# A change to a kernel

A Trainium2 kernel in Tile for eight cores. Each change is traced through the code before it is run; then its result is given, and at the end why.

## The inputs

From the reference program:

~~~python
kernel_name = 'mk_early_fusion_d2_tok_img256_r4_f450c7'
~~~

The reference program's inputs, by name, type and shape, before any split over the cores:

~~~text
x: bfloat16 [8, 64, 128, 64]
txt: bfloat16 [8, 32, 64]
L0_tok_W: bfloat16 [64, 1152]
L0_attn_w_qkv: bfloat16 [64, 192]
L0_attn_b_qkv: bfloat16 [192]
L0_attn_w_out: bfloat16 [64, 64]
L0_attn_b_out: bfloat16 [64]
L0_ffn_gate_w: bfloat16 [64, 16]
L0_ffn_gate_b: bfloat16 [16]
L0_ffn_w1: bfloat16 [16, 64, 128]
L0_ffn_b1: bfloat16 [16, 128]
L0_ffn_w2: bfloat16 [16, 128, 64]
L0_ffn_b2: bfloat16 [16, 64]
L0_ffn_gamma: bfloat16 [64]
L0_ffn_beta: bfloat16 [64]
L1_attn_E: bfloat16 [64, 256]
L1_attn_Dx: bfloat16 [256, 64]
L1_attn_Dy: bfloat16 [256, 64]
L1_ffn_Wg: bfloat16 [8, 64]
L1_ffn_bg: bfloat16 [8]
L1_ffn_W1: bfloat16 [8, 256, 64]
L1_ffn_b1: bfloat16 [8, 256]
L1_ffn_W2: bfloat16 [8, 64, 256]
L1_ffn_b2: bfloat16 [8, 64]
~~~

## The kernel

This version passes the check below. Lines that stand in the diff are not repeated here, as marked.

~~~python
import numpy as np
import ml_dtypes
from concourse import mybir
import concourse.bass as bass
F32 = mybir.dt.float32
BF16 = mybir.dt.bfloat16
ACT = mybir.ActivationFunctionType
ALU = mybir.AluOpType
# ... lines 9 to 14 stand in the diff
def kernel(tc, ins, outs):
    nc = tc.nc
    out = outs[0]
    bfnp = ml_dtypes.bfloat16
    t = np.arange(16)[None, :]
    f = np.arange(9)[:, None]
    dft = np.concatenate([np.cos(2 * np.pi * t * f / 16) / 4, -np.sin(2 * np.pi * t * f / 16) / 4], 0)
    hi = dft.astype(bfnp).astype(np.float32)
    lo = (dft - hi)
# ... lines 24 to 33 stand in the diff
    from contextlib import ExitStack
    with ExitStack() as es:
        cp = es.enter_context(tc.tile_pool(name="const", bufs=1))
        wp = es.enter_context(tc.tile_pool(name="work", bufs=2))
        pp = es.enter_context(tc.tile_pool(name="pexp", bufs=3))
# ... lines 39 to 47 stand in the diff
        wsrc = ins["L0_tok_W"].rearrange("o (r c) -> r o c", c=64)
        nc.sync.dma_start(out=wl[0:18], in_=wsrc)
        nc.scalar.dma_start(out=wl[18:36], in_=wsrc)
        dftt = cp.tile([36, 16], BF16, name="dftt")
        nc.gpsimd.dma_start(out=dftt[:], in_=c_dft[:, :])
        X = cp.tile([128, 17, 4, 64], BF16, name="X")
        xs = x[0].rearrange("c (s tp j) v -> tp c s (j v)", tp=2, j=4)
        for q in range(2):
            for tp in range(2):
                eng = nc.sync if tp == 0 else nc.scalar
                eng.dma_start(out=X[tp * 64:(tp + 1) * 64, q * 8:(q + 1) * 8].rearrange("p s j v -> p s (j v)"), in_=xs[tp, :, q * 8:(q + 1) * 8])
        for tp in range(2):
            nc.gpsimd.dma_start(out=X[tp * 64:(tp + 1) * 64, 16], in_=x[0, :, 127:128, :].to_broadcast([64, 4, 64]))
        idf = cp.tile([128, 128], F32, name="idf")
        nc.gpsimd.dma_start(out=idf[:], in_=c_idf[:, :])
        idb = cp.tile([128, 128], BF16, name="idb")
        nc.sync.dma_start(out=idb[:], in_=c_idb[:, :])
        wqkv = cp.tile([65, 192], BF16, name="wqkv")
        nc.sync.dma_start(out=wqkv[0:64], in_=ins["L0_attn_w_qkv"][:, :])
        nc.sync.dma_start(out=wqkv[64:65], in_=ins["L0_attn_b_qkv"][None, :])
        txb = cp.tile([32, 64], BF16, name="txb")
        nc.sync.dma_start(out=txb[:], in_=ins["txt"][0])
        wo = cp.tile([65, 64], BF16, name="wo")
        nc.sync.dma_start(out=wo[0:64], in_=ins["L0_attn_w_out"][:, :])
        nc.sync.dma_start(out=wo[64:65], in_=ins["L0_attn_b_out"][None, :])
        gw0 = cp.tile([65, 16], BF16, name="gw0")
        nc.sync.dma_start(out=gw0[0:64], in_=ins["L0_ffn_gate_w"][:, :])
        nc.sync.dma_start(out=gw0[64:65], in_=ins["L0_ffn_gate_b"][None, :])
        w1a = cp.tile([65, 16, 128], BF16, name="w1a")
        nc.gpsimd.dma_start(out=w1a[0:64], in_=ins["L0_ffn_w1"].rearrange("e h f -> h e f"))
        nc.gpsimd.dma_start(out=w1a[64:65], in_=ins["L0_ffn_b1"][None, :, :])
        w2a = cp.tile([128, 16, 64], BF16, name="w2a")
        nc.gpsimd.dma_start(out=w2a[:], in_=ins["L0_ffn_w2"].rearrange("e f h -> f e h"))
        b2a = cp.tile([16, 64], BF16, name="b2a")
        nc.sync.dma_start(out=b2a[:], in_=ins["L0_ffn_b2"][:, :])
        gb = cp.tile([128, 2, 64], BF16, name="gb")
        nc.sync.dma_start(out=gb[:, 0], in_=ins["L0_ffn_gamma"][:].partition_broadcast(128))
        nc.sync.dma_start(out=gb[:, 1], in_=ins["L0_ffn_beta"][:].partition_broadcast(128))
        Er = cp.tile([64, 256], BF16, name="Er")
        nc.sync.dma_start(out=Er[:], in_=ins["L1_attn_E"][:, :])
        cen = cp.tile([64, 64], BF16, name="cen")
        nc.sync.dma_start(out=cen[:], in_=c_cen[:, :])
# ... lines 90 to 97 stand in the diff
        nc.sync.dma_start(out=gw1[64:65], in_=ins["L1_ffn_bg"][None, :])
        W1r = cp.tile([128, 16, 64], BF16, name="W1r")
        nc.gpsimd.dma_start(out=W1r[:], in_=ins["L1_ffn_W1"].rearrange("e (k p) d -> p (e k) d", p=128))
        W2r = cp.tile([64, 8, 256], BF16, name="W2r")
        nc.gpsimd.dma_start(out=W2r[:], in_=ins["L1_ffn_W2"].rearrange("e d h -> d e h"))
        w1b = cp.tile([65, 16, 128], BF16, name="w1b")
        nc.sync.dma_start(out=w1b[64:65], in_=ins["L1_ffn_b1"].rearrange("e (k p) -> (e k) p", p=128)[None, :, :])
        b2b = cp.tile([8, 64], BF16, name="b2b")
        nc.sync.dma_start(out=b2b[:], in_=ins["L1_ffn_b2"][:, :])
        epst = cp.tile([128, 4], F32, name="epst")
        nc.vector.memset(epst[:, 0:1], EPS)
        nc.vector.memset(epst[:, 1:2], EPS * EPS)
        onesb = cp.tile([128, 128], BF16, name="onesb")
        nc.vector.memset(onesb[:], 1.0)
        o64 = cp.tile([64, 1], BF16, name="o64")
# ... lines 113 to 247 stand in the diff
            nc.scalar.activation(pe_[:, :, 0:N], sc[:, :, 0:N], ACT.Exp, scale=0.125)
# ... lines 249 to 272 stand in the diff
            for it in range(nt):
                nc.tensor.matmul(p[0:P, it], lhsT=xT[:, it * P:(it + 1) * P], rhs=gw[:], start=True, stop=True, skip_group_check=True)
            lg = wp.tile([128, nt, E], F32, name="lg" + nm)
            nc.vector.tensor_copy(lg[0:P], p[0:P])
            mx = wp.tile([128, nt, 8], F32, name="mx" + nm)
# ... lines 278 to 395 stand in the diff
                for k in range(2):
                    nc.tensor.matmul(pq[0:P, it, 0:64], lhsT=yy[:, k, it * P:(it + 1) * P], rhs=ET[:, k], start=(k == 0), stop=(k == 1), skip_group_check=True)
# ... lines 398 to 435 stand in the diff
~~~

## The check

Each version is built for the chip and then run in the instruction-level simulator with its race detector on. The run must end, and the outputs must be finite and agree with the reference within bounds. A version can fail by a data race, a semaphore race, a deadlock, NaN or inf, wrong values, a read of memory that it has not written, or a refusal by the build. The simulator fills memory that was never written with NaN and refuses most reads of bytes that still belong to an earlier tile. Tile gives a tile its slot at its first write; tiles of one tag take their slots in the order in which the code first writes them, while other ready work may be reordered; a deadlock over slots is found when the kernel is built. The race detector takes semaphore waits and drains, with what follows from them, as order. Queue order serves between TensorE's matmuls and transposes, except in the row-tile case below; on another engine it does not order a compute instruction's write after an earlier compute instruction's read, whatever the distance. It also counts as data races, when nothing orders them, two engines on one PSUM bank and 32-partition quadrant, reads included; two matmuls from different row tiles of one tiling mode into one bank and quadrant; and two Pool instructions in which different Q7 cores both read or both write the same 16 partitions, the cores being counted from each operand's start partition. A wait on an engine's compute instruction covers its earlier compute instructions. Most reads of SBUF or PSUM bytes last written under another tensor's name are refused, padding included.

## Change 1, to the kernel above

~~~diff
--- before.py
+++ after.py
@@ -9,6 +9,7 @@
 EPS = 1e-5
 T = 1056
 NT = 9
+SAFE = 87.5
 def input_shard_spec():
     b8 = (("core_a", "core_b", "hbm"), None, None)
     return {"x": b8 + (None,), "txt": b8}
@@ -24,10 +25,14 @@
     dft2 = np.concatenate([hi, lo], 0)
     dft2 = dft2.reshape(36, 2, 2, 4).transpose(0, 2, 1, 3).reshape(36, 16).astype(bfnp)
     s_ = np.arange(128)[:, None]
-    tau = np.arange(T)[None, :]
+    tau = np.arange(256)[None, :]
     m0 = np.where(tau > s_, 0.97 ** (np.maximum(tau - 1 - s_, 0).astype(np.float64)), 0.0).astype(bfnp)
     c_dft = nc.inline_tensor(np.ascontiguousarray(dft2), name="c_dft")
     c_mask = nc.inline_tensor(np.ascontiguousarray(m0), name="c_mask")
+    dct = np.broadcast_to(0.97 ** np.arange(256, dtype=np.float64), (128, 256)).astype(bfnp)
+    dcs = (0.97 ** (255 - np.arange(256, dtype=np.float64))).reshape(2, 128).T.astype(np.float32)
+    c_dct = nc.inline_tensor(np.ascontiguousarray(dct), name="c_dct")
+    c_dcs = nc.inline_tensor(np.ascontiguousarray(dcs), name="c_dcs")
     c_idf = nc.inline_tensor(np.eye(128, dtype=np.float32), name="c_idf")
     c_idb = nc.inline_tensor(np.eye(128).astype(bfnp), name="c_idb")
     c_cen = nc.inline_tensor((np.eye(64) - 1.0 / 64).astype(bfnp), name="c_cen")
@@ -39,9 +44,9 @@
         ps = es.enter_context(tc.tile_pool(name="ps", bufs=2, space=bass.MemoryType.PSUM))
         dp = es.enter_context(tc.tile_pool(name="dram", bufs=1, space=bass.MemoryType.DRAM))
         def wk(shape, dt=F32):
-            return ps.tile(shape, dt, tag="wk", name="wk")
-        def acc(shape, dt=F32):
-            return ps.tile(shape, dt, tag="acc", name="acc")
+            return ps.tile(shape, dt, tag="wk", name="wk", bufs=3)
+        def scp(shape=(128, 2, 512), dt=F32):
+            return ps.tile(list(shape), dt, tag="sc", name="sc", bufs=2)
         nc.scalar.preload_act_table_set("natural_log_exp_and_others")
         x = ins["x"]
         wl = cp.tile([36, 64, 64], BF16, name="wl")
@@ -90,8 +95,12 @@
         Dr = cp.tile([128, 4, 64], BF16, name="Dr")
         nc.gpsimd.dma_start(out=Dr[:, 0:2], in_=ins["L1_attn_Dx"].rearrange("(k p) d -> p k d", p=128))
         nc.gpsimd.dma_start(out=Dr[:, 2:4], in_=ins["L1_attn_Dy"].rearrange("(k p) d -> p k d", p=128))
-        mask = cp.tile([128, T], BF16, name="mask")
-        nc.gpsimd.dma_start(out=mask[:], in_=c_mask[:, :])
+        mask = cp.tile([128, 256], BF16, name="mask")
+        nc.sync.dma_start(out=mask[:], in_=c_mask[:, :])
+        dct = cp.tile([128, 256], BF16, name="dct")
+        nc.sync.dma_start(out=dct[:], in_=c_dct[:, :])
+        dcs = cp.tile([128, 2], F32, name="dcs")
+        nc.sync.dma_start(out=dcs[:], in_=c_dcs[:, :])
         wgr = cp.tile([8, 64], BF16, name="wgr")
         nc.sync.dma_start(out=wgr[:], in_=ins["L1_ffn_Wg"][:, :])
         gw1 = cp.tile([65, 8], BF16, name="gw1")
@@ -113,135 +122,189 @@
         nc.vector.memset(o64[:], 1.0 / 64)
         epsr = cp.tile([128, 256], F32, name="epsr")
         nc.gpsimd.memset(epsr[:], 1e-12)
+        negh = cp.tile([128, NT], F32, name="negh")
+        nc.vector.memset(negh[:], -0.5)
+        ring = [cp.tile([65, 256], BF16, name="ring%d" % i) for i in range(6)]
+        for r_ in ring:
+            nc.vector.memset(r_[64:65], 1.0)
+        ring_ctr = [0]
+        def next_ring():
+            ring_ctr[0] += 1
+            return ring[ring_ctr[0] % len(ring)]
+        x1T = cp.tile([65, T], BF16, name="x1T")
+        nc.vector.memset(x1T[64:65], 1.0)
+        wqp = cp.tile([65, 2, 2, 4, 32], BF16, name="wqp")
+        nc.vector.memset(wqp[:], 0.0)
+        nc.vector.memset(wqp[64:65, 1, :, :, 8:9], 1.0)
+        for a in range(2):
+            nc.vector.tensor_copy(wqp[:, a, :, :, 0:8], wqkv[:, a * 64:(a + 1) * 64].rearrange("p (h g d) -> p h g d", h=2, g=4))
+        vA = cp.tile([128, 8, 8, 9], BF16, name="vA")
+        nc.gpsimd.memset(vA[:], 1.0)
+        vX = cp.tile([128, 2, 4, 9], BF16, name="vX")
+        nc.gpsimd.memset(vX[:], 0.0)
+        kX = cp.tile([128, 2, 128], BF16, name="kX")
+        nc.gpsimd.memset(kX[:], 0.0)
+        for g in range(4):
+            nc.gpsimd.memset(vX[32 * g:32 * g + 32, :, g, 8:9], 1.0)
+        wsq = cp.tile([65, 128], BF16, name="wsq")
+        nc.vector.tensor_tensor(wsq[:], wqkv[:, 0:128], wqkv[:, 0:128], ALU.mult)
+        pb = wk([1, 128])
+        nc.tensor.matmul(pb[:], lhsT=onesb[0:65, 0:1], rhs=wsq[:], start=True, stop=True)
+        fb = cp.tile([1, 18], F32, name="fb")
+        nc.vector.tensor_reduce(out=fb[:, 0:16], in_=pb[:].rearrange("p (h d) -> p h d", d=8), axis=mybir.AxisListType.X, op=ALU.add)
+        nc.vector.tensor_tensor(fb[:, 0:8], fb[:, 0:8], fb[:, 8:16], ALU.mult)
+        nc.vector.tensor_reduce(out=fb[:, 16:17], in_=fb[:, 0:8], axis=mybir.AxisListType.X, op=ALU.max)
+        flag = cp.tile([1, 1], mybir.dt.int32, name="flag")
+        nc.vector.tensor_scalar(flag[:], fb[:, 16:17], SAFE, None, ALU.is_gt)
         pw = wk([128, 64, 8])
         for o in range(64):
             for tp in range(2):
                 nc.tensor.matmul(pw[tp * 64:(tp + 1) * 64, o, :], lhsT=wl[:, o, :], rhs=dftt[:, tp * 8:(tp + 1) * 8], start=True, stop=True, skip_group_check=True)
         weff = cp.tile([128, 8, 64], BF16, name="weff")
         nc.vector.tensor_copy(weff[:].rearrange("p k o -> p o k"), pw[:])
-        pe = acc([128, 512])
+        pe = wk([128, 512])
         for k in range(8):
             s, jj = k // 4, k % 4
             for g in range(2):
                 nc.tensor.matmul(pe[g * 64:(g + 1) * 64, :], lhsT=weff[:, k, :], rhs=X[:, s:s + 16, jj, g * 32:(g + 1) * 32], start=(k == 0), stop=(k == 7), skip_group_check=True)
         emb = cp.tile([128, 32, 16], F32, name="emb")
-        nc.vector.tensor_copy(emb[:].rearrange("p v n -> p n v"), pe[:].rearrange("p (n v) -> p n v", n=16))
+        pev = pe[:].rearrange("p (n v) -> p n v", n=16)
+        nc.vector.tensor_copy(emb[:, 0:16].rearrange("p v n -> p n v"), pev[:, :, 0:16])
+        nc.scalar.copy(emb[:, 16:32].rearrange("p v n -> p n v"), pev[:, :, 16:32])
         h = cp.tile([128, NT, 64], F32, name="h")
         pt = wk([128, 4, 2, 64])
         for r in range(4):
             nc.tensor.transpose(pt[:, r].rearrange("p a b -> p (a b)"), emb[:, r * 8:(r + 1) * 8, :].rearrange("p v n -> p (v n)"), idf[:])
-        nc.vector.tensor_copy(h[:, 0:8].rearrange("p (g r) d -> p r g d", g=2), pt[:])
+        nc.vector.tensor_copy(h[:, 0:4], pt[:, :, 0])
+        nc.scalar.copy(h[:, 4:8], pt[:, :, 1])
         nc.vector.memset(h[:, 8], 0.0)
         nc.vector.tensor_copy(h[0:32, 8], txb[:])
         def rsq(dst, src, bias):
             P = src.shape[0]
             nc.scalar.activation(dst, src, ACT.Ln, bias=bias[0:P])
             nc.scalar.activation(dst, dst, ACT.Exp, scale=-0.5)
+        def rsq_pool(dst, src, eps):
+            P, n = src.shape[0], src.shape[1]
+            nc.gpsimd.tensor_scalar(dst, src, eps, 1.0, ALU.add, ALU.mult)
+            nc.gpsimd.tensor_tensor(dst, dst, negh[0:P, 0:n], ALU.pow)
         def stats(src, P, nt, nm):
-            st = wp.tile([128, NT, 6], F32, name="st")
+            st = wp.tile([128, NT, 6], F32, name="st" + nm)
             mv = wp.tile([128, NT, 2], F32, name="mv" + nm)
             for i in range(nt):
                 nc.vector.bn_stats(st[0:P, i], src[0:P, i])
                 nc.vector.bn_aggr(mv[0:P, i], st[0:P, i])
             return mv
-        def ln(src, P, nt, nm):
+        def ln(src, P, nt, nm, act=False, dt=BF16):
             mv = stats(src, P, nt, nm)
             r = wp.tile([128, NT], F32, name="r" + nm)
-            rsq(r[0:P, 0:nt], mv[0:P, 0:nt, 1], epst[:, 0:1])
-            o = wp.tile([128, NT, 64], BF16, name="ln" + nm)
+            if act:
+                rsq(r[0:P, 0:nt], mv[0:P, 0:nt, 1], epst[:, 0:1])
+            else:
+                rsq_pool(r[0:P, 0:nt], mv[0:P, 0:nt, 1], EPS)
+            o = wp.tile([128, NT, 64], dt, name="ln" + nm)
             for i in range(nt):
                 nc.vector.tensor_scalar(o[0:P, i], src[0:P, i], mv[0:P, i, 0:1], r[0:P, i:i + 1], ALU.subtract, ALU.mult)
             return o, mv, r
-        def to_T(src, P, nt, dst, D=64):
+        def to_T(src, P, nt, dst, D=64, eng=None):
             for i0 in range(0, nt, 4):
                 n = min(4, nt - i0)
                 p = wk([128, 1024], BF16)
                 for i in range(n):
                     nc.tensor.transpose(p[0:D, i * P:(i + 1) * P], src[0:P, i0 + i], idb[0:P, 0:P])
-                nc.vector.tensor_copy(dst[:, i0 * P:(i0 + n) * P], p[0:D, 0:n * P])
-        x1, _, _ = ln(h, 128, NT, "1")
-        x1T = cp.tile([65, T], BF16, name="x1T")
-        nc.gpsimd.memset(x1T[64:65], 1.0)
-        to_T(x1, 128, 8, x1T[0:64, 0:1024])
-        to_T(x1[:, 8:9], 32, 1, x1T[0:64, 1024:1056])
-        wqp = cp.tile([65, 2, 2, 4, 32], BF16, name="wqp")
-        nc.gpsimd.memset(wqp[:], 0.0)
-        for a in range(2):
-            nc.gpsimd.tensor_copy(wqp[:, a, :, :, 0:8], wqkv[:, a * 64:(a + 1) * 64].rearrange("p (h g d) -> p h g d", h=2, g=4))
+                (eng or nc.vector.tensor_copy)(dst[:, i0 * P:(i0 + n) * P], p[0:D, 0:n * P])
+        x1 = cp.tile([128, NT, 64], BF16, name="x1")
+        for i0, n, P in ((0, 4, 128), (4, 4, 128), (8, 1, 32)):
+            mv = stats(h[:, i0:i0 + n], P, n, "1_%d" % i0)
+            r = wp.tile([128, NT], F32, name="r1_%d" % i0)
+            rsq(r[0:P, 0:n], mv[0:P, 0:n, 1], epst[:, 0:1])
+            for i in range(n):
+                (nc.gpsimd if i % 2 else nc.vector).tensor_scalar(x1[0:P, i0 + i], h[0:P, i0 + i], mv[0:P, i, 0:1], r[0:P, i:i + 1], ALU.subtract, ALU.mult)
+            to_T(x1[:, i0:i0 + n], P, n, x1T[0:64, i0 * 128:i0 * 128 + n * P], eng=nc.scalar.copy if i0 == 4 else None)
         qT = cp.tile([128, 2, T], BF16, name="qT")
         kT = cp.tile([128, 2, T], BF16, name="kT")
-        spans = [(0, 512), (512, 512), (1024, 32)]
         for a, dst in ((1, kT), (0, qT)):
             for hf in range(2):
-                for (c0, n) in spans:
-                    p = wk([128, 512])
-                    nc.tensor.matmul(p[:, 0:n], lhsT=wqp[:, a, hf].rearrange("p g d -> p (g d)"), rhs=x1T[:, c0:c0 + n], start=True, stop=True)
-                    (nc.vector.tensor_copy if hf else nc.scalar.copy)(dst[:, hf, c0:c0 + n], p[:, 0:n])
-        vA = cp.tile([128, 8, 8, 9], BF16, name="vA")
-        nc.gpsimd.memset(vA[:], 1.0)
+                p = scp()
+                for ci in range(2):
+                    nc.tensor.matmul(p[:, ci], lhsT=wqp[:, a, hf].rearrange("p g d -> p (g d)"), rhs=x1T[:, ci * 512:(ci + 1) * 512], start=True, stop=True)
+                (nc.vector.tensor_copy if hf else nc.scalar.copy)(dst[:, hf, 0:1024], p[:].rearrange("p a b -> p (a b)"))
+        p = wk([128, 2, 2, 32])
+        for a, dst in ((1, kT), (0, qT)):
+            for hf in range(2):
+                nc.tensor.matmul(p[:, a, hf], lhsT=wqp[:, a, hf].rearrange("p g d -> p (g d)"), rhs=x1T[:, 1024:1056], start=True, stop=True, skip_group_check=True)
+        nc.vector.tensor_copy(kT[:, :, 1024:1056], p[:, 1])
+        nc.vector.tensor_copy(qT[:, :, 1024:1056], p[:, 0])
         for half in range(2):
             p = wk([128, 4, 64])
             for i in range(4):
                 m = half * 4 + i
                 nc.tensor.matmul(p[:, i], lhsT=x1T[:, m * 128:(m + 1) * 128], rhs=wqkv[:, 128:192], start=True, stop=True, skip_group_check=True)
             nc.vector.tensor_copy(vA[:, half * 4:half * 4 + 4, :, 0:8].rearrange("p m h d -> p (m h) d"), p[:].rearrange("p m (h d) -> p (m h) d", d=8))
-        vX = cp.tile([128, 2, 4, 9], BF16, name="vX")
-        nc.gpsimd.memset(vX[:], 0.0)
         xrep = cp.tile([65, 4, 32], BF16, name="xrep")
         nc.gpsimd.tensor_copy(xrep[:], x1T[:, None, 1024:1056].to_broadcast([65, 4, 32]))
         p = wk([128, 64])
         nc.tensor.matmul(p[:], lhsT=xrep[:].rearrange("p a b -> p (a b)"), rhs=wqkv[:, 128:192], start=True, stop=True)
-        kX = cp.tile([128, 2, 128], BF16, name="kX")
-        nc.gpsimd.memset(kX[:], 0.0)
         for g in range(4):
             sl = slice(32 * g, 32 * g + 32)
-            nc.gpsimd.memset(vX[sl, :, g, 8:9], 1.0)
             nc.vector.tensor_copy(vX[sl, :, g, 0:8], p[sl].rearrange("p (h g d) -> p h g d", h=2, g=4)[:, :, g])
             nc.gpsimd.tensor_copy(kX[sl, :, 32 * g:32 * g + 32], kT[sl, :, 1024:1056])
-        def wtr(dst, src, P, M, n):
-            i = 0
-            while i < n:
-                c = min(n - i, 1024 // P, 8)
-                p = wk([128, 1024], BF16)
-                for j in range(c):
-                    nc.tensor.transpose(p[0:M, j * P:(j + 1) * P], src(i + j), idb[0:P, 0:P])
-                nc.vector.tensor_copy(dst(i, c), p[0:M, 0:c * P])
-                i += c
+        fv = nc.values_load(flag[0:1, 0:1], engines=(mybir.EngineType.PE, mybir.EngineType.DVE), min_val=0, max_val=1)
+        with tc.If(fv > 0):
+            for it in range(NT):
+                P = min(128, T - it * 128)
+                cs = slice(it * 128, it * 128 + P)
+                M = wp.tile([128, 2, 128], F32, name="Mx")
+                nc.vector.memset(M[:], 0.0)
+                for hf in range(2):
+                    for g in range(4):
+                        sl = slice(32 * g, 32 * g + 8)
+                        p = scp()
+                        p2 = wk([128, 32])
+                        for ci in range(2):
+                            nc.tensor.matmul(p[0:P, ci], lhsT=qT[sl, hf, cs], rhs=kT[sl, hf, ci * 512:(ci + 1) * 512], start=True, stop=True)
+                        nc.tensor.matmul(p2[0:P], lhsT=qT[sl, hf, cs], rhs=kT[sl, hf, 1024:1056], start=True, stop=True)
+                        m1 = wp.tile([128, 2], F32, name="m1")
+                        nc.vector.tensor_reduce(out=m1[0:P, 0:1], in_=p[0:P], axis=mybir.AxisListType.XY, op=ALU.max)
+                        nc.vector.tensor_reduce(out=m1[0:P, 1:2], in_=p2[0:P], axis=mybir.AxisListType.X, op=ALU.max)
+                        nc.vector.tensor_scalar(M[0:P, hf, 32 * g + 8:32 * g + 9], m1[0:P, 0:1], m1[0:P, 1:2], -1.0, ALU.max, ALU.mult)
+                for hf in range(2):
+                    p2 = wk([128, 128])
+                    nc.tensor.transpose(p2[:, 0:P], M[0:P, hf], idf[0:P, 0:P])
+                    nc.vector.tensor_tensor(qT[:, hf, cs], qT[:, hf, cs], p2[:, 0:P], ALU.add)
         DT = cp.tile([64, 4, 128], BF16, name="DT")
         ET = cp.tile([128, 2, 64], BF16, name="ET")
         w2b = cp.tile([128, 16, 64], BF16, name="w2b")
         def prep_weights():
-            wtr(lambda i, c: DT[:, i:i + c].rearrange("p a b -> p (a b)"), lambda i: Dr[:, i], 128, 64, 4)
+            def wtr(dst, src, P, M, n):
+                i = 0
+                while i < n:
+                    c = min(n - i, 1024 // P, 8)
+                    p = wk([128, 1024], BF16)
+                    for j in range(c):
+                        nc.tensor.transpose(p[0:M, j * P:(j + 1) * P], src(i + j), idb[0:P, 0:P])
+                    nc.vector.tensor_copy(dst(i, c), p[0:M, 0:c * P])
+                    i += c
+                    yield
+            yield from wtr(lambda i, c: DT[:, i:i + c].rearrange("p a b -> p (a b)"), lambda i: Dr[:, i], 128, 64, 4)
             p = wk([128, 2, 64])
             for i in range(2):
                 nc.tensor.matmul(p[:, i], lhsT=Er[:, i * 128:(i + 1) * 128], rhs=cen[:], start=True, stop=True, skip_group_check=True)
             nc.vector.tensor_copy(ET[:], p[:])
-            wtr(lambda i, c: gw1[0:64, :], lambda i: wgr[:], 8, 64, 1)
-            wtr(lambda i, c: w1b[0:64, i:i + c].rearrange("p a b -> p (a b)"), lambda i: W1r[:, i], 128, 64, 16)
-            wtr(lambda i, c: w2b[:, i:i + c].rearrange("p a b -> p (a b)"), lambda i: W2r[:, i // 2, (i % 2) * 128:(i % 2 + 1) * 128], 64, 128, 16)
-        blocks = [(256 * b, 128, 2, 2 * b) for b in range(4)]
-        txt_blk = (1024, 32, 1, 8)
-        def attention(blk):
-            t0, P, nt, m0_ = blk
+            yield
+            yield from wtr(lambda i, c: gw1[0:64, :], lambda i: wgr[:], 8, 64, 1)
+            yield from wtr(lambda i, c: w1b[0:64, i:i + c].rearrange("p a b -> p (a b)"), lambda i: W1r[:, i], 128, 64, 16)
+            yield from wtr(lambda i, c: w2b[:, i:i + c].rearrange("p a b -> p (a b)"), lambda i: W2r[:, i // 2, (i % 2) * 128:(i % 2 + 1) * 128], 64, 128, 16)
+        blocks = [(256 * b, 128, 2, 2 * b) for b in range(4)] + [(1024, 32, 1, 8)]
+        TXT = 4
+        def attention(bi):
+            t0, P, nt, m0_ = blocks[bi]
             N = P * nt
-            O = acc([128, nt, 8, 9])
+            O = ps.tile([128, nt, 8, 9], F32, tag="O", name="O", bufs=1)
             first = [True]
             def av(o, l, r, last=False):
                 nc.tensor.matmul(o, lhsT=l, rhs=r, start=first[0], stop=last, skip_group_check=True)
                 first[0] = False
-            def step(groups, items, last):
-                sc = ps.tile([128, 2, 512], F32, tag="sc", name="sc")
-                n = len(items) * N
-                for ii, (hf, jt) in enumerate(items):
-                    for gi, g in enumerate(groups):
-                        nc.tensor.matmul(sc[:, gi, ii * N:(ii + 1) * N], lhsT=kT[32 * g:32 * g + 8, hf, jt * 128:(jt + 1) * 128], rhs=qT[32 * g:32 * g + 8, hf, t0:t0 + N], start=True, stop=True, skip_group_check=True)
-                pe_ = pp.tile([128, 2, 512], BF16, name="pe_")
-                nc.scalar.activation(pe_[:, :, 0:n], sc[:, :, 0:n], ACT.Exp, scale=0.125)
-                for ii, (hf, jt) in enumerate(items):
-                    for gi, g in enumerate(groups):
-                        for it in range(nt):
-                            av(O[0:P, it, hf * 4 + g, :], pe_[:, gi, ii * N + it * P:ii * N + (it + 1) * P], vA[:, jt, hf * 4 + g, :])
-            sc = ps.tile([128, 2, 512], F32, tag="sc", name="sc")
+            sc = scp()
             for hf in range(2):
                 nc.tensor.matmul(sc[:, hf, 0:N], lhsT=kX[:, hf, :], rhs=qT[:, hf, t0:t0 + N], start=True, stop=True, skip_group_check=True)
             pe_ = pp.tile([128, 2, 512], BF16, name="pe_")
@@ -249,24 +312,39 @@
             for hf in range(2):
                 for it in range(nt):
                     av(O[0:P, it, hf * 4:hf * 4 + 4, :], pe_[:, hf, it * P:(it + 1) * P], vX[:, hf])
-            per = 512 // N
+            yield
+            per = min(512 // N, 16)
             allitems = [(hf, jt) for hf in range(2) for jt in range(8)]
             for gp in range(2):
-                for i0 in range(0, 16, min(per, 16)):
-                    step((2 * gp, 2 * gp + 1), allitems[i0:i0 + per], False)
+                groups = (2 * gp, 2 * gp + 1)
+                for i0 in range(0, 16, per):
+                    items = allitems[i0:i0 + per]
+                    sc = scp()
+                    n = len(items) * N
+                    for ii, (hf, jt) in enumerate(items):
+                        for gi, g in enumerate(groups):
+                            nc.tensor.matmul(sc[:, gi, ii * N:(ii + 1) * N], lhsT=kT[32 * g:32 * g + 9, hf, jt * 128:(jt + 1) * 128], rhs=qT[32 * g:32 * g + 9, hf, t0:t0 + N], start=True, stop=True, skip_group_check=True)
+                    pe_ = pp.tile([128, 2, 512], BF16, name="pe_")
+                    nc.scalar.activation(pe_[:, :, 0:n], sc[:, :, 0:n], ACT.Exp, scale=0.125)
+                    for ii, (hf, jt) in enumerate(items):
+                        for gi, g in enumerate(groups):
+                            for it in range(nt):
+                                av(O[0:P, it, hf * 4 + g, :], pe_[:, gi, ii * N + it * P:ii * N + (it + 1) * P], vA[:, jt, hf * 4 + g, :])
+                    yield
             rec = wp.tile([128, nt * 8], F32, name="rec")
             Of = O[:].rearrange("p n h d -> p (n h) d")
             nc.vector.reciprocal(rec[0:P], Of[0:P, :, 8])
             ao = wp.tile([128, nt, 64], BF16, name="ao")
             nc.vector.tensor_tensor(ao[0:P].rearrange("p n (h d) -> p (n h) d", d=8), Of[0:P, :, 0:8], rec[0:P, :, None].to_broadcast([P, nt * 8, 8]), ALU.mult)
-            aoT = wp.tile([65, 256], BF16, name="aoT")
-            nc.gpsimd.memset(aoT[64:65], 1.0)
+            aoT = next_ring()
             to_T(ao, P, nt, aoT[0:64, 0:N])
             p = wk([128, nt, 64])
             for it in range(nt):
                 nc.tensor.matmul(p[0:P, it], lhsT=aoT[:, it * P:(it + 1) * P], rhs=wo[:], start=True, stop=True, skip_group_check=True)
             hb = h[0:P, m0_:m0_ + nt]
             nc.vector.tensor_tensor(hb, hb, p[0:P], ALU.add)
+            yield
+        scr_ctr = [0]
         def gate(xT, P, nt, gw, E, nm):
             N = P * nt
             p = wk([128, nt, E])
@@ -278,118 +356,179 @@
             for it in range(nt):
                 nc.vector.max(mx[0:P, it], lg[0:P, it])
             d = wp.tile([128, nt, E], F32, name="d" + nm)
-            msk = wp.tile([128, nt, E], F32, name="msk" + nm)
             nc.vector.tensor_tensor(d[0:P], lg[0:P], mx[0:P, :, 0:1].to_broadcast([P, nt, E]), ALU.subtract)
-            nc.vector.tensor_tensor(msk[0:P], lg[0:P], mx[0:P, :, 1:2].to_broadcast([P, nt, E]), ALU.is_ge)
             nc.scalar.activation(d[0:P], d[0:P], ACT.Exp)
-            nc.vector.tensor_tensor(d[0:P], d[0:P], msk[0:P], ALU.mult)
-            sm = wp.tile([128, nt], F32, name="sm" + nm)
-            nc.vector.tensor_reduce(out=sm[0:P], in_=d[0:P], axis=mybir.AxisListType.X, op=ALU.add)
-            nc.vector.reciprocal(sm[0:P], sm[0:P])
             c = wp.tile([128, nt, E], BF16, name="c" + nm)
-            nc.vector.tensor_tensor(c[0:P], d[0:P], sm[0:P, :, None].to_broadcast([P, nt, E]), ALU.mult)
+            for it in range(nt):
+                nc.vector.scalar_tensor_tensor(c[0:P, it], lg[0:P, it], mx[0:P, it, 1:2], d[0:P, it], ALU.is_ge, ALU.mult)
             cT = wp.tile([E, 256], BF16, name="cT" + nm)
             to_T(c, P, nt, cT[:, 0:N], D=E)
-            scr = dp.tile([E, N], BF16, name="scr%s%d" % (nm, scr_ctr[0]))
-            scr_ctr[0] += 1
-            nc.sync.dma_start(out=scr[:, :], in_=cT[:, 0:N])
-            cb = wp.tile([128, E, 256], BF16, name="cb" + nm)
-            nc.sync.dma_start(out=cb[:, :, 0:N], in_=scr[:, :].partition_broadcast(128))
-            return cT, cb
-        scr_ctr = [0]
-        def ffn(xT, P, nt, cT, cb, w1, w2, b2, kpe, nm):
+            rs = wp.tile([128, nt], F32, name="rs" + nm)
+            nc.vector.tensor_reduce(out=rs[0:P], in_=c[0:P], axis=mybir.AxisListType.X, op=ALU.add)
+            nc.vector.reciprocal(rs[0:P], rs[0:P])
+            return cT, rs
+        def ffn(xT, P, nt, gw, w1, w2, b2, kpe, nm, tail):
             N = P * nt
-            A = acc([128, nt, 64])
-            for it in range(nt):
-                nc.tensor.matmul(A[0:P, it], lhsT=cT[:, it * P:(it + 1) * P], rhs=b2[:], start=(it == 0), stop=False, skip_group_check=True)
+            E = 16 // kpe
+            cT, rs = gate(xT, P, nt, gw, E, nm)
+            yield
+            hs = wp.tile([128, 16, 256], BF16, name="hs" + nm)
+            if not tail:
+                scr = dp.tile([E, N], BF16, name="scr%s%d" % (nm, scr_ctr[0]))
+                scr_ctr[0] += 1
+                nc.sync.dma_start(out=scr[:, :], in_=cT[:, 0:N])
+                cb = wp.tile([128, E, 256], BF16, name="cb" + nm)
+                nc.sync.dma_start(out=cb[:, :, 0:N], in_=scr[:, :].partition_broadcast(128))
+                yield
+            cbp = None
             for i0 in range(0, 16, 2):
                 p = wk([128, 2, 256])
                 for j in range(2):
                     nc.tensor.matmul(p[:, j, 0:N], lhsT=w1[:, i0 + j], rhs=xT[:, 0:N], start=True, stop=True, skip_group_check=True)
-                hs = wp.tile([128, 2, 256], BF16, name="hs" + nm)
-                cbv = cb[:, i0:i0 + 2, 0:N] if kpe == 1 else cb[:, i0 // 2:i0 // 2 + 1, 0:N].to_broadcast([128, 2, N])
-                nc.vector.scalar_tensor_tensor(hs[:, :, 0:N], p[:, :, 0:N], 0.0, cbv, ALU.max, ALU.mult)
-                for j in range(2):
-                    for it in range(nt):
-                        nc.tensor.matmul(A[0:P, it], lhsT=hs[:, j, it * P:(it + 1) * P], rhs=w2[:, i0 + j], start=False, stop=(i0 == 14 and j == 1), skip_group_check=True)
-            return A
-        def stage_ffn0(blk):
-            t0, P, nt, m0_ = blk
+                if tail:
+                    hr = wp.tile([128, 2, 256], BF16, name="hr" + nm, bufs=4)
+                    nc.scalar.activation(hr[:, :, 0:N], p[:, :, 0:N], ACT.Relu)
+                    if kpe == 1 or i0 % 4 == 0:
+                        cbp = wk([128, 2, 256])
+                        for j in range(2):
+                            e = i0 // kpe + j
+                            nc.tensor.matmul(cbp[:, j, 0:N], lhsT=idb[0:E, e:e + 1].to_broadcast([E, 128]), rhs=cT[:, 0:N], start=True, stop=True, skip_group_check=True)
+                    cbv = cbp[:, :, 0:N] if kpe == 1 else cbp[:, (i0 // 2) % 2:(i0 // 2) % 2 + 1, 0:N].to_broadcast([128, 2, N])
+                    nc.vector.tensor_tensor(hs[:, i0:i0 + 2, 0:N], hr[:, :, 0:N], cbv, ALU.mult)
+                else:
+                    cbv = cb[:, i0:i0 + 2, 0:N] if kpe == 1 else cb[:, i0 // 2:i0 // 2 + 1, 0:N].to_broadcast([128, 2, N])
+                    if i0 % 8 == 6:
+                        hr = wp.tile([128, 2, 256], BF16, name="hr" + nm, bufs=4)
+                        nc.scalar.activation(hr[:, :, 0:N], p[:, :, 0:N], ACT.Relu)
+                        nc.gpsimd.tensor_tensor(hs[:, i0:i0 + 2, 0:N], hr[:, :, 0:N], cbv, ALU.mult)
+                    else:
+                        nc.vector.scalar_tensor_tensor(hs[:, i0:i0 + 2, 0:N], p[:, :, 0:N], 0.0, cbv, ALU.max, ALU.mult)
+                yield
+            A = wk([128, nt, 64])
+            for it in range(nt):
+                nc.tensor.matmul(A[0:P, it], lhsT=cT[:, it * P:(it + 1) * P], rhs=b2[:], start=(it == 0), stop=False, skip_group_check=True)
+            for i in range(16):
+                for it in range(nt):
+                    nc.tensor.matmul(A[0:P, it], lhsT=hs[:, i, it * P:(it + 1) * P], rhs=w2[:, i], start=False, stop=(i == 15), skip_group_check=True)
+            return A, rs
+        def stage_ffn0(bi, tail):
+            t0, P, nt, m0_ = blocks[bi]
             N = P * nt
             hb = h[:, m0_:m0_ + nt]
-            x2, _, _ = ln(hb, P, nt, "2")
-            x2T = wp.tile([65, 256], BF16, name="x2T")
-            nc.gpsimd.memset(x2T[64:65], 1.0)
+            x2, _, _ = ln(hb, P, nt, "2", act=tail)
+            nc.gpsimd.tensor_tensor(hb[0:P], hb[0:P], gb[0:P, 1:2].to_broadcast([P, nt, 64]), ALU.add)
+            x2T = next_ring()
             to_T(x2, P, nt, x2T[0:64, 0:N])
-            cT, cb = gate(x2T, P, nt, gw0, 16, "a")
-            A = ffn(x2T, P, nt, cT, cb, w1a, w2a, b2a, 1, "a")
+            yield
+            A, rs = yield from ffn(x2T, P, nt, gw0, w1a, w2a, b2a, 1, "a", tail)
             y = wp.tile([128, nt, 64], F32, name="y")
-            nc.vector.tensor_tensor(y[0:P], A[0:P], x2[0:P, 0:nt], ALU.add)
-            yn, _, _ = ln(y, P, nt, "y")
-            yg = wp.tile([128, nt, 64], F32, name="yg")
-            nc.gpsimd.tensor_tensor(yg[0:P], yn[0:P, 0:nt], gb[0:P, 0:1].to_broadcast([P, nt, 64]), ALU.mult)
-            nc.gpsimd.tensor_tensor(yg[0:P], yg[0:P], gb[0:P, 1:2].to_broadcast([P, nt, 64]), ALU.add)
-            nc.gpsimd.tensor_tensor(hb[0:P], hb[0:P], yg[0:P], ALU.add)
+            for it in range(nt):
+                nc.vector.scalar_tensor_tensor(y[0:P, it], A[0:P, it], rs[0:P, it:it + 1], x2[0:P, it], ALU.mult, ALU.add)
+            yield
+            yn, _, _ = ln(y, P, nt, "y", act=tail, dt=F32)
+            nc.vector.tensor_tensor(yn[0:P, 0:nt], yn[0:P, 0:nt], gb[0:P, 0:1].to_broadcast([P, nt, 64]), ALU.mult)
+            nc.vector.tensor_tensor(hb[0:P], hb[0:P], yn[0:P, 0:nt], ALU.add)
+            yield
         xT = cp.tile([128, 2, T], BF16, name="xT")
-        lnv = cp.tile([128, NT, 64], BF16, name="lnv")
         R = cp.tile([128, T + 1], F32, name="R")
         nc.vector.memset(R[:, 0:1], 0.0)
-        def stage_l1(blk):
-            t0, P, nt, m0_ = blk
+        Sf = cp.tile([128, 2, 64], F32, name="Sf")
+        l1_next = [0]
+        def stage_l1(bi, tail):
+            t0, P, nt, m0_ = blocks[bi]
             N = P * nt
             hb = h[:, m0_:m0_ + nt]
-            v, mv, r = ln(hb, P, nt, "v")
-            r2 = wp.tile([128, NT], F32, name="r2")
-            nc.vector.tensor_tensor(r2[0:P, 0:nt], r[0:P, 0:nt], r[0:P, 0:nt], ALU.mult)
-            nc.vector.tensor_tensor(r2[0:P, 0:nt], r2[0:P, 0:nt], mv[0:P, 0:nt, 1], ALU.mult)
-            rsq(r2[0:P, 0:nt], r2[0:P, 0:nt], epst[:, 0:1])
-            for it in range(nt):
-                nc.gpsimd.tensor_scalar(lnv[0:P, m0_ + it], v[0:P, it], r2[0:P, it:it + 1], None, ALU.mult)
+            v, mv, r = ln(hb, P, nt, "v", act=tail)
             vT = wp.tile([64, 256], BF16, name="vT")
             to_T(v, P, nt, vT[:, 0:N])
+            r2 = wp.tile([128, NT], F32, name="r2")
+            nc.gpsimd.tensor_tensor(r2[0:P, 0:nt], r[0:P, 0:nt], r[0:P, 0:nt], ALU.mult)
+            nc.gpsimd.tensor_tensor(r2[0:P, 0:nt], r2[0:P, 0:nt], mv[0:P, 0:nt, 1], ALU.mult)
+            rsq_pool(r2[0:P, 0:nt], r2[0:P, 0:nt], EPS)
+            lnv = wp.tile([128, nt, 64], BF16, name="lnv")
+            lnd = wp.tile([128, nt, 64], BF16, name="lnd")
+            for it in range(nt):
+                nc.gpsimd.tensor_scalar(lnv[0:P, it], v[0:P, it], r2[0:P, it:it + 1], 1.0, ALU.mult, ALU.mult)
+                if bi != TXT:
+                    nc.gpsimd.tensor_scalar(lnd[0:P, it], v[0:P, it], r2[0:P, it:it + 1], dcs[0:P, it:it + 1], ALU.mult, ALU.mult)
+            yield
             pu = wk([128, 2, 256])
             for k in range(2):
                 nc.tensor.matmul(pu[:, k, 0:N], lhsT=DT[:, k], rhs=vT[:, 0:N], start=True, stop=True, skip_group_check=True)
             u = wp.tile([128, 2, 256], BF16, name="u")
             nc.scalar.activation(u[:, :, 0:N], pu[:, :, 0:N], ACT.Relu)
+            yield
             pU = wk([128, 256])
             for k in range(2):
                 nc.tensor.matmul(pU[:, 0:N], lhsT=onesb[:], rhs=u[:, k, 0:N], start=(k == 0), stop=(k == 1))
+            while l1_next[0] != bi:
+                yield
             nc.vector.tensor_tensor_scan(R[:, t0 + 1:t0 + 1 + N], pU[:, 0:N], epsr[:, 0:N], R[:, t0:t0 + 1], ALU.max, ALU.min)
             d = wp.tile([128, 256], F32, name="dd")
             nc.vector.scalar_tensor_tensor(d[:, 0:N], R[:, t0:t0 + N], 0.97e12, pU[:, 0:N], ALU.mult, ALU.add)
             nc.vector.tensor_scalar(d[:, 0:N], d[:, 0:N], 1e-12, None, ALU.max)
+            yield
             nc.scalar.activation(d[:, 0:N], d[:, 0:N], ACT.Ln)
             bb = wp.tile([128, 256], F32, name="bb")
             nc.scalar.activation(bb[:, 0:N], d[:, 0:N], ACT.Exp, scale=-1.0)
             a = wp.tile([128, 256], F32, name="aa")
-            nc.gpsimd.tensor_scalar(a[:, 0:N], bb[:, 0:N], 0.97, None, ALU.mult)
+            nc.gpsimd.tensor_scalar(a[:, 0:N], bb[:, 0:N], 0.97, 1.0, ALU.mult, ALU.mult)
             bu = wp.tile([128, 2, 256], F32, name="bu")
             nc.vector.tensor_tensor(bu[:, :, 0:N], u[:, :, 0:N], bb[:, None, 0:N].to_broadcast([128, 2, N]), ALU.mult)
             for k in range(2):
                 init = 0.0 if t0 == 0 else xT[:, k, t0 - 1:t0]
                 nc.vector.tensor_tensor_scan(xT[:, k, t0:t0 + N], a[:, 0:N], bu[:, k, 0:N], init, ALU.mult, ALU.add)
-            As = acc([64, 256])
-            tiles = list(range(m0_ + nt))
-            for s in tiles:
-                s0 = s * 128
-                Ps = min(128, T - s0)
-                off = max(0, s0 - t0)
+            xd = wp.tile([128, 2, 256], BF16, name="xd")
+            if bi:
+                nc.gpsimd.tensor_tensor(xd[:, :, 0:N], xT[:, :, t0:t0 + N], dct[:, None, 0:N].to_broadcast([128, 2, N]), ALU.mult)
+                Sb = wp.tile([128, 2, 64], BF16, name="Sb")
+                nc.gpsimd.tensor_copy(Sb[:], Sf[:])
+            yield
+            Pms = []
+            for s in range(nt):
+                off = s * 128
                 G = wk([128, 256])
                 for k in range(2):
-                    nc.tensor.matmul(G[0:Ps, off:N], lhsT=xT[:, k, s0:s0 + Ps], rhs=xT[:, k, t0 + off:t0 + N], start=(k == 0), stop=(k == 1))
-                Pm = wp.tile([128, 256], BF16, name="Pm")
-                nc.vector.tensor_tensor(Pm[0:Ps, off:N], G[0:Ps, off:N], mask[0:Ps, t0 + off - s0:t0 - s0 + N], ALU.mult)
-                nc.tensor.matmul(As[:, off:N], lhsT=lnv[0:Ps, s], rhs=Pm[0:Ps, off:N], start=(s == 0), stop=(s == tiles[-1]), skip_group_check=True)
+                    nc.tensor.matmul(G[0:P, off:N], lhsT=xT[:, k, t0 + off:t0 + off + P], rhs=xT[:, k, t0 + off:t0 + N], start=(k == 0), stop=(k == 1))
+                Pm = wp.tile([128, 256], BF16, name="Pm%d" % s)
+                nc.vector.tensor_tensor(Pm[0:P, off:N], G[0:P, off:N], mask[0:P, 0:N - off], ALU.mult)
+                Pms.append(Pm)
+            if bi < 3 or bi == 3:
+                xk = wk([128, nt, 2, 128], BF16)
+                for it in range(nt):
+                    for k in range(2):
+                        nc.tensor.transpose(xk[:, it, k], xT[:, k, t0 + it * 128:t0 + (it + 1) * 128], idb[:])
+                xs_ = wp.tile([128, nt, 2, 128], BF16, name="xs_")
+                nc.scalar.copy(xs_[:], xk[:])
+                yield
+                dS = wk([128, 2, 64])
+                for k in range(2):
+                    for it in range(nt):
+                        nc.tensor.matmul(dS[:, k], lhsT=xs_[:, it, k], rhs=lnd[:, it], start=(it == 0), stop=(it == nt - 1), skip_group_check=True)
+                if bi == 0:
+                    nc.vector.tensor_copy(Sf[:], dS[:])
+                else:
+                    nc.vector.scalar_tensor_tensor(Sf[:], Sf[:], float(0.97 ** 256), dS[:], ALU.mult, ALU.add)
+            l1_next[0] += 1
+            yield
+            As = wk([64, 256])
+            if bi:
+                for k in range(2):
+                    nc.tensor.matmul(As[:, 0:N], lhsT=Sb[:, k], rhs=xd[:, k, 0:N], start=(k == 0), stop=False, skip_group_check=True)
+            for s in range(nt):
+                off = s * 128
+                nc.tensor.matmul(As[:, off:N], lhsT=lnv[0:P, s], rhs=Pms[s][0:P, off:N], start=(s == 0 and bi == 0), stop=(s == nt - 1), skip_group_check=True)
             aT = wp.tile([64, 256], BF16, name="aT")
             sq = wp.tile([64, 256], BF16, name="sq")
             nc.vector.tensor_copy(aT[:, 0:N], As[:, 0:N])
             nc.scalar.activation(sq[:, 0:N], As[:, 0:N], ACT.Square)
+            yield
             py = wk([128, 2, 256])
             for k in range(2):
                 nc.tensor.matmul(py[:, k, 0:N], lhsT=DT[:, 2 + k], rhs=aT[:, 0:N], start=True, stop=True, skip_group_check=True)
             yy = wp.tile([128, 2, 256], BF16, name="yy")
             nc.vector.scalar_tensor_tensor(yy[:, :, 0:N], py[:, :, 0:N], 0.0, xT[:, :, t0:t0 + N], ALU.max, ALU.mult)
+            yield
             pq = wk([128, nt, 66])
             for it in range(nt):
                 nc.tensor.matmul(pq[0:P, it, 64:65], lhsT=sq[:, it * P:(it + 1) * P], rhs=o64[:], start=True, stop=True, skip_group_check=True)
@@ -398,38 +537,52 @@
             mw = stats(pq[:, :, 0:64], P, nt, "w")
             rw = wp.tile([128, NT], F32, name="rw")
             nc.vector.scalar_tensor_tensor(rw[0:P, 0:nt], pq[0:P, :, 64], EPS, mw[0:P, 0:nt, 1], ALU.mult, ALU.add)
-            rsq(rw[0:P, 0:nt], rw[0:P, 0:nt], epst[:, 1:2])
+            if tail:
+                rsq(rw[0:P, 0:nt], rw[0:P, 0:nt], epst[:, 1:2])
+            else:
+                rsq_pool(rw[0:P, 0:nt], rw[0:P, 0:nt], EPS * EPS)
             for it in range(nt):
                 nc.vector.scalar_tensor_tensor(hb[0:P, it], pq[0:P, it, 0:64], rw[0:P, it:it + 1], hb[0:P, it], ALU.mult, ALU.add)
-        obs = {}
-        def stage_ffn1(blk):
-            t0, P, nt, m0_ = blk
+            yield
+        def stage_ffn1(bi, tail):
+            t0, P, nt, m0_ = blocks[bi]
             N = P * nt
             hb = h[:, m0_:m0_ + nt]
-            x3, _, _ = ln(hb, P, nt, "3")
-            x3T = wp.tile([65, 256], BF16, name="x3T")
-            nc.gpsimd.memset(x3T[64:65], 1.0)
+            x3, _, _ = ln(hb, P, nt, "3", act=tail)
+            x3T = next_ring()
             to_T(x3, P, nt, x3T[0:64, 0:N])
-            cT, cb = gate(x3T, P, nt, gw1, 8, "b")
-            A = ffn(x3T, P, nt, cT, cb, w1b, w2b, b2b, 2, "b")
+            yield
+            A, rs = yield from ffn(x3T, P, nt, gw1, w1b, w2b, b2b, 2, "b", tail)
             ob = cp.tile([P, nt, 64], BF16, name="ob%d" % m0_)
-            nc.vector.tensor_tensor(ob[:], A[0:P], hb[0:P], ALU.add)
-            return ob
-        evs = {b[3]: cp.tile([b[1], 8, b[2], 64], BF16, name="ev%d" % b[3]) for b in blocks + [txt_blk]}
-        with tc.collective(replica_groups=[list(range(8))], shared_outs=[e[:] for e in evs.values()], sems=5) as cc:
-            attention(txt_blk)
-            prep_weights()
-            stage_ffn0(txt_blk)
-            order = blocks + [txt_blk]
-            for bi, blk in enumerate(order):
-                if bi < 4:
-                    attention(blk)
-                    stage_ffn0(blk)
-                stage_l1(blk)
-                ob = stage_ffn1(blk)
-                t0, P, nt, m0_ = blk
-                ev = evs[m0_]
-                cc.remote_dma_broadcast_einops(ev[:], ob[:], remote_sem=cc.sems[bi], repeat="R p n d -> S p R n d")
-                cc.wait_inc(cc.sems[bi], 16, acquire=[ev[:]])
-                for it in range(nt):
-                    nc.sync.dma_start(out=out[:, t0 + it * P:t0 + (it + 1) * P, :].rearrange("r p d -> p r d"), in_=ev[:, :, it])
+            for it in range(nt):
+                nc.vector.scalar_tensor_tensor(ob[:, it], A[0:P, it], rs[0:P, it:it + 1], hb[0:P, it], ALU.mult, ALU.add)
+            yield
+            ev = evs[bi]
+            cc.remote_dma_broadcast_einops(ev[:], ob[:], remote_sem=cc.sems[bi], repeat="R p n d -> S p R n d")
+            cc.wait_inc(cc.sems[bi], 16, acquire=[ev[:]])
+            for it in range(nt):
+                nc.sync.dma_start(out=out[:, t0 + it * P:t0 + (it + 1) * P, :].rearrange("r p d -> p r d"), in_=ev[:, :, it])
+        def rest(bi):
+            yield from stage_ffn0(bi, bi >= 3 and bi != TXT)
+            yield from stage_l1(bi, bi >= 3)
+            yield from stage_ffn1(bi, bi >= 2)
+        evs = [cp.tile([b[1], 8, b[2], 64], BF16, name="ev%d" % i) for i, b in enumerate(blocks)]
+        with tc.collective(replica_groups=[list(range(8))], shared_outs=[e[:] for e in evs], sems=5) as cc:
+            def run(g):
+                for _ in g:
+                    pass
+            pwg = prep_weights()
+            active = []
+            for bi in (0, 1, TXT, 2, 3):
+                g = attention(bi)
+                for _ in g:
+                    next(pwg, None)
+                    for c in list(active):
+                        if next(c, "end") == "end":
+                            active.remove(c)
+                active.append(rest(bi))
+            run(pwg)
+            while active:
+                for c in list(active):
+                    if next(c, "end") == "end":
+                        active.remove(c)
~~~

### Trace

1. Hunks in order.
 - Constants: `SAFE` is new, the mask shrinks to 256 columns, and `c_dct`, `c_dcs` are added.
 - Pools: `wk` gets `bufs=3`, `scp` is tag "sc" with `bufs=2`, and `acc` is gone.
 - Loads of `mask`, `dct`, `dcs` on sync.
 - Setup: `negh`, a six-tile `ring`, early `x1T`, `wqp`, `vA`, `vX`, `kX`, and a bound `flag`. After it come the embedding, `rsq_pool`, `stats`/`ln`/`to_T`, batched q/k, and `tc.If(fv > 0)`.
 - `prep_weights`, `attention`, `ffn`, `stage_ffn0`, `stage_l1`, `stage_ffn1` become generators. `stage_l1` carries a state `Sf` and waits on `l1_next`.
 - The driver interleaves blocks in the order 0, 1, TXT(4), 2, 3.

2. PSUM space. `wk` tiles are at most 2 KiB per partition (`[128, 1024]` BF16, `[128, 2, 256]` F32), so 3 banks. "sc" is `[128, 2, 512]` F32, 2 banks by 2 slots, so 4. "O" is 2·8·9·4 = 576 bytes, 1 bank. The sum is 8, exactly the eight banks that the Trainium skill's PSUM page gives. It fits.

3. Setup operands. `wqp[64:65, 1, :, :, 8:9]` is set to 1.0 for k, and q's column 8 stays 0, so the ninth row multiplies 1 by 0 unless the If adds minus the maximum. `wqp` is zeroed before the column copies. Score matmuls for two groups g start at different partitions, hence different row tiles, but write `sc[:, gi, ...]`, one bank per gi, so those two do not share a bank. `vX[sl, :, g, 8:9]` is set after the zero memset. Pool instructions touch only SBUF here: `hr`, `cb`, `h`, `xT`. Nothing fails.

4. Ring. Is a ring tile rewritten, in code order, before its last reader? Each block takes three (`aoT`, `x2T`, `x3T`). The longest life is `x2T` or `x3T`, from its stage's first segment to the last w1 matmul, about ten driver rounds. In ten rounds at most three other blocks take a ring tile or two, and six further takes do not occur. It closes.

5. Segments per block, by yields. `attention` has 1 + 16 + 1 = 18 for N = 256 (per = 2) and 1 + 2 + 1 = 4 for N = 32 (per = 16). `stage_ffn0` without tail takes 13 calls: x2, gate, cb, eight i0, y, end; with tail 12. In `stage_l1` the next call does `ln` and `lnv`, the second `u`, the third `pU` and the wait `while l1_next[0] != bi`; the sixth does `l1_next[0] += 1`. So a nontail block writes `lnv` at call 14, `pU` at 16, and increments at 19.

6. Schedule of l1.
 - Block 0 starts at attention(1) round 1; its call 19 falls at round 1 of attention(TXT), giving `l1_next` = 1.
 - Block 1 starts there; call 14 is attention(2) round 10, and call 19 is round 15, giving 2.
 - TXT starts at attention(2) round 1: call 14 at round 14, call 16 at round 16. Its index is 4 and `l1_next` is 2, so it waits.
 - Block 2 starts at attention(3) round 1: call 14 at round 14, call 19 at drain round 1, giving 3.
 - Block 3 (tail) starts in the drain, increments at call 18, giving 4. TXT resumes at drain round 19.

 The Python loop ends; the wait itself is no endless loop.

7. Which slots does TXT hold while it waits? `pU` holds one of three `wk` slots. Block 2's `cbp` in the tail of ffn1 holds a second across a yield. The third remains, and each other use (`p` then `activation(hr)`, `to_T`, `G`, `xk`, `dS`) frees it without needing another held slot. In a tail step `p` is freed by the Relu before `cbp` needs a slot. No cycle in `wk`. TXT's `u` is one of two; block 2's `u` is the other, last read at its `bu` in call 17, before block 3's `u`. That closes too.

8. The tag of `lnv`. In `ln` the output is `o = wp.tile([128, NT, 64], dt, name="ln" + nm)`, and `stage_l1` calls it with `"v"`, so that tile is named "lnv". A few lines on: `lnv = wp.tile([128, nt, 64], BF16, name="lnv")`, in the same pool. Before the change the second was `cp.tile([128, NT, 64], BF16, name="lnv")`, in another pool. Does the name decide the tag when none is given? The passing code made all five `ev%d` tiles in one comprehension in `cp` with `bufs=1`, all passed at once to `shared_outs`; with a tag by anything but the name they would be five live tiles on one slot. So the name decides, and both share tag "lnv" with two slots.

9. Running that tag by hand, first writes in code order: v0, L0, v1, L1, vT, LT, v2, L2, v3, L3 (v the `ln` output, L the scaled one).
 - v0 and L0 take both slots. v0 is read by `to_T` and by the `lnv`/`lnd` loop, then freed.
 - v1 takes that slot. L1 needs L0's slot; L0's last read is the `As` matmul at block 0's call 20, already behind. Good.
 - vT takes v1's slot. LT waits for L1, whose `As` read stands at attention(2) round 16, after LT in the code. That read does not depend on LT, so the scheduler can run it first. Good.
 - v2 takes vT's slot. L2 now needs a slot: one holds v2, the other LT.

10. Can either be freed? v2 is read by `nc.gpsimd.tensor_scalar(lnv[0:P, it], v[0:P, it], r2..., ...)`, the very instruction that writes L2, so v2 is not free until L2 has a slot. LT is read by `nc.tensor.matmul(As[:, off:N], lhsT=lnv[0:P, s], rhs=Pms[s]...)` of TXT. Its `Pms` comes from `xT[:, k, 1024:1056]`, scanned from `init = xT[:, k, t0 - 1:t0]` with t0 = 1024, column 1023, which block 3 writes.

11. Block 3's `xT` comes from `u`, from `vT`, from v3. v3 is a first write of tag "lnv" after L2, so it gets its slot after L2. The chain is L2 → LT freed → As of TXT → block 3's xT → v3 → L2. It does not depend on timing; no reordering breaks it, since tiles of one tag keep their order and every other link is data.

12. Other shared names. "r2" is also both `ln(..., "2")`'s `r` and the tile in `stage_l1`; both are read within their own segment and held across no wait. `rw`, `dd` and `da`/`db` are distinct. Block 3's state update and `Sb` taken before it follow code order: `Sb` copies `Sf` before `dS` is added. The values look consistent: `dcs` carries 0.97^(255−s), `dct` 0.97^t, and the carry 0.97^256.

13. Weighing. No operand traced here is clearly refused at trace time, though Pool's `ALU.pow` and the `values_load` are not ruled on by the Trainium skill and leave a small chance of a refusal. The slot cycle on "lnv" is certain on every schedule and is met when Tile assigns slots, before any simulation. The forecast is a deadlock over SBUF slots found by the build.

Verdict before the run: it deadlocks (chance of passing: 6 in 100).

### Result

The version deadlocked.

~~~text
concourse.bass_interp.DeadlockException: Deadlock detected!
Tile lnv_3437 (needed by I-3439, InstTensorScalarPtr from kernel.py::451) is waiting for a slot of tag 'lnv' (without tag= or offset=, a tile's tag is its name) of pool 'work' (bufs=2); all of that tag's slots are held by lnv_2850, lnv_3424.
If the tiles on a line above must be live at the same time, raise bufs= for their tag or give some of them another tag.
Core 0, ins I-3568, InstMatmult from kernel.py::520 deadlocked waiting for instruction I-3439, InstTensorScalarPtr from kernel.py::451 to complete in instruction I-3568
Core 0, ins I-3569, InstMatmult from kernel.py::520 deadlocked waiting for instruction I-3441, InstTensorScalarPtr from kernel.py::451 to complete in instruction I-3569
Core 0, ins I-3569, InstMatmult from kernel.py::520 deadlocked waiting for instruction I-3568, InstMatmult from kernel.py::520 to start in instruction I-3569
Core 0, ins I-3572, InstTensorCopy from kernel.py::523 deadlocked waiting for instruction I-3569, InstMatmult from kernel.py::520 to complete in instruction I-3572
Core 0, ins I-3572, InstTensorCopy from kernel.py::523 deadlocked waiting for instruction I-3568, InstMatmult from kernel.py::520 to complete in instruction I-3572
Core 0, ins I-3573, InstActivation from kernel.py::524 deadlocked waiting for instruction I-3569, InstMatmult from kernel.py::520 to complete in instruction I-3573
Core 0, ins I-3573, InstActivation from kernel.py::524 deadlocked waiting for instruction I-3572, InstTensorCopy from kernel.py::523 to complete in instruction I-3573
Core 0, ins I-3597, InstMatmult from kernel.py::528 deadlocked waiting for instruction I-3572, InstTensorCopy from kernel.py::523 to complete in instruction I-3597
Core 0, ins I-3598, InstMatmult from kernel.py::528 deadlocked waiting for instruction I-3572, InstTensorCopy from kernel.py::523 to complete in instruction I-3598
Core 0, ins I-3598, InstMatmult from kernel.py::528 deadlocked wait
~~~

## Trying a fix

Steps 8 to 11 found it: lnv_3437 is block 2's scaled tile, lnv_2850 likely TXT's, and lnv_3424 the `ln` output that I-3439 reads. The scaled tile needs its own tag. Step 12's shared "r2" is the same slip, so it is renamed too.

~~~diff
--- before.py
+++ after.py
@@ -442,9 +442,9 @@
             vT = wp.tile([64, 256], BF16, name="vT")
             to_T(v, P, nt, vT[:, 0:N])
-            r2 = wp.tile([128, NT], F32, name="r2")
+            r2 = wp.tile([128, NT], F32, name="rscaled")
             nc.gpsimd.tensor_tensor(r2[0:P, 0:nt], r[0:P, 0:nt], r[0:P, 0:nt], ALU.mult)
             nc.gpsimd.tensor_tensor(r2[0:P, 0:nt], r2[0:P, 0:nt], mv[0:P, 0:nt, 1], ALU.mult)
             rsq_pool(r2[0:P, 0:nt], r2[0:P, 0:nt], EPS)
-            lnv = wp.tile([128, nt, 64], BF16, name="lnv")
+            lnv = wp.tile([128, nt, 64], BF16, name="lnscaled")
             lnd = wp.tile([128, nt, 64], BF16, name="lnd")
             for it in range(nt):
~~~

The `ln` outputs now free each other without waiting for TXT. On the new tag TXT keeps one of two slots, and blocks 2 and 3 share the other, since block 2's `As` matmul needs nothing of block 3. The two new tags add about 0.6 KiB per partition. `pU` of TXT and a held `cbp` still leave one `wk` slot. What remains is a fault never simulated so far, such as Pool's `pow` or the If arm. Chance of passing: 76 in 100.

The patched version passed the check.

The run confirms that separate tags remove the deadlock, and the fault is cured with no order added and no overlap given up; the patched version was not run on a chip. It costs slots of two new tags. The rename of "r2" was not tested alone: both tiles of that name are read within their own segments, so it is not shown to be needed. Whether the run entered the If arm is not shown.

## Why change 1 failed

The rule that decides is that a tile without `tag=` or `offset=` takes its name as its tag, within its pool; the message states it. Before the change the scaled values stood in one tile of pool "const", written block by block. No slot of "work" was held for them, so a block that waited could not keep a later block's `ln` output out.

On a chip. The build stops while the instructions are being ordered, so no program exists and nothing reaches a chip.

The trace in hindsight. The forecast was right. Step 8 decided it, by seeing that `"ln" + nm` with "v" equals `name="lnv"`, and steps 9 to 11 closed the circle. Recounted, the calls agree: `lnv` at call 14, `pU` at 16, the increment at 19 (18 for block 3), with `l1_next` at 3 in drain round 1. Step 8 inferred the tag rule from the `ev%d` tiles, and the message now states it. Step 13 left `ALU.pow` and `values_load` open; the patched version keeps both and passed, so neither is refused by this check. Step 7's finding for `wk` is borne out as well: the patched version leaves `bufs=3` as it is and does not deadlock.

To carry over. When a change moves a tile to another pool or interleaves blocks, build every tile name in that pool, including those formed from a helper's prefix and argument. Then run each shared tag's first writes in code order, looking for a held tile whose last use depends on a later first write of the same tag.
